# A change to a kernel

A Trainium2 kernel in raw Bass. Each change is traced through the code before it is run; then its result is given, and at the end why.

## The inputs

The reference program's inputs, by name, type and shape:

~~~text
L0_attn_hidden_states: float32 [16, 256, 128]
L0_attn_Wq: float32 [128, 128]
L0_attn_Wk: float32 [128, 128]
L0_attn_Wv: float32 [128, 128]
L0_attn_Wg: float32 [128, 128]
L0_attn_Wo: float32 [128, 128]
L0_attn_sk_w1: float32 [128, 16]
L0_attn_sk_w2: float32 [16, 256]
L0_attn_sk_b2: float32 [256]
L0_attn_sv_w1: float32 [128, 16]
L0_attn_sv_w2: float32 [16, 256]
L0_attn_sv_b2: float32 [256]
L0_attn_gnorm_w: float32 [32]
L0_ffn_router_ln_w: float32 [128]
L0_ffn_router_ln_b: float32 [128]
L0_ffn_router_w: float32 [128, 8]
L0_ffn_router_b: float32 [8]
L0_ffn_exp_ln_w: float32 [8, 128]
L0_ffn_exp_ln_b: float32 [8, 128]
L0_ffn_w1: float32 [8, 128, 512]
L0_ffn_b1: float32 [8, 512]
L0_ffn_w2: float32 [8, 512, 128]
L0_ffn_b2: float32 [8, 128]
L0_ffn_out_ln_w: float32 [128]
L0_ffn_out_ln_b: float32 [128]
L0_c: float32 [16, 128]
L0_wmod: float32 [128, 768]
~~~

## The kernel

This version passes the check below. Parts that the changes do not touch are left out, as marked.

~~~python
import numpy as np
from contextlib import ExitStack
import concourse.bass as bass
from concourse import mybir
F32 = mybir.dt.float32
BF16 = mybir.dt.bfloat16
U32 = mybir.dt.uint32
ACT = mybir.ActivationFunctionType
ALU = mybir.AluOpType
AX = mybir.AxisListType
P = 128
NB = 16
T = 256
D = 128
H = 4
HD = D // H
M = 64
LOW = 16
NE = 8
FF = 512
NC = FF // P
NT = NB * T // P
EPS = 1e-5
CLAMP = 32.0
# ... lines 25 to 31 stand in the diff
BTW = D + NC + 3
WBW = FF + BTW
# ... lines 34 to 39 stand in the diff
        def sb(name, shape, dt=F32):
            return ctx.enter_context(nc.sbuf_tensor(name, shape, dt))
# ... lines 42 to 44 left out
        banks = [ctx.enter_context(nc.psum_tensor(f"bank{i}", [P, 512], F32)) for i in range(8)]
        b3, b4, b5, b6, b7 = banks[3:]
        x_sb = sb("x_sb", [P, NT, D])
        Wq, Wqr, Wk, Wkr, Wv, Wg, Wo, Wog = [sb(n, [P, D]) for n in ("Wq", "Wqr", "Wk", "Wkr", "Wv", "Wg", "Wo", "Wog")]
# ... lines 49 to 51 left out
        ident = sb("ident", [P, P])
# ... lines 53 to 55 left out
        vec_rows = sb("vec_rows", [P, D])
        vecT = sb("vecT", [P, 96])
# ... lines 58 to 72 stand in the diff
        rlog = sb("rlog", [P, NT, NE])
        xe_dram = nc.dram_tensor("xe_dram", [PADROW + NE * P, RW], F32, kind="Internal").ap()
        wb_dram = nc.dram_tensor("wb_dram", [(NE + 1) * P, WBW], F32, kind="Internal").ap()
        top, topi = sb("top", [P, NT, 8]), sb("topi", [P, NT, 8], U32)
# ... lines 77 to 83 stand in the diff
        exp_i, row_i = sb("exp_i", [1, NS], I32), sb("row_i", [1, NS], I32)
        ctx = ExitStack()
        bt_sb = sb("bt_sb", [P, NE, BTW])
        padrow = sb("padrow", [P, 2 * NE, RW])
# ... lines 88 to 91 left out
        count_i, ntile, tend, jump = sb("count_i", [1, NE], I32), sb("ntile", [1, NE]), sb("tend", [1, NE]), sb("jump", [1, NE])
        past, exp_f, row_f, ebase = sb("past", [1, NE, NS]), sb("exp_f", [1, NS]), sb("row_f", [1, NS]), sb("ebase", [1, NE])
# ... lines 94 to 100 stand in the diff
        Qx = sb("Qx", [P, 2, H, T])
        qT = sb("qT", [P, T])
# ... lines 103 to 118 left out
        mx = sb("mx", [P, 2, H]); rsum = sb("rsum", [P, 2, H])
        lgs = sb("lgs", [P, 2, 2, H * M])
# ... lines 121 to 134 stand in the diff
        def need(eng, name, batch):
            if isinstance(batch, int) and not 0 <= batch < NB:
                return
            eng.wait_ge(S[name], batch + 1)
        def need_apart(eng, name, batch):
            eng.wait_ge(S["vec_tp"], 1)
            need(eng, name, batch)
        def live(batch):
            return not isinstance(batch, int) or 0 <= batch < NB
# ... lines 144 to 160 left out
        def put_pad(eng, e):
# ... lines 162 to 164 left out
            eng.dma_start(xe_dram[bass.ds(row, P), :], padrow[:, e, :]).then_inc(S["pad_st"], 16)
        block = ctx.enter_context(nc.Block())
        @block.sync
        def _(sp):
# ... lines 169 to 182 left out
            sp.dma_start(rbias[:], inp["router_b"].partition_broadcast(P)).then_inc(S["ld_w"], 16)
            sp.dma_start(x_sb[:, 4:NT, :], xv[:, 4:NT, :]).then_inc(S["ld_x"], 16)
            sp.dma_start(bt_sb[:, :, B2 - FF:B2 - FF + D], inp["b2"].rearrange("e d -> (e d)").partition_broadcast(P).rearrange("p (e d) -> p e d", e=NE)).then_inc(S["ld_b2"], 16)
            sp.dma_start(w2s[:], inp["w2"].rearrange("e (c p) d -> p e c d", p=P)).then_inc(S["ld_ffn"], 16)
            sp.wait_ge(S["mod_rdy"], 2)
            sp.dma_start(mod_dram, mod_rows[:]).then_inc(S["mod_st"], 16)
# ... lines 189 to 191 left out
            wv = wb_dram.rearrange("(e p) w -> p e w", p=P)
            sp.dma_start(wv[:, 0:NE, FF:WBW], bt_sb[:]).then_inc(S["wb_st"], 16)
# ... lines 194 to 204 stand in the diff
                    sp.dma_start(wb_dram[NE * P:(NE + 1) * P, 0:FF], inp["w1"][NE - 1]).then_inc(S["wb_st"], 16)
            pipeline(sp, iteration)
# ... lines 207 to 210 left out
            sp.wait_ge(S["xs_st"], 16 * NC2)
        N_QK, N_W = 6, 9
        @block.gpsimd
        def _(pool):
            def gate_step(a, k):
                need(pool, "sig_rdy", a)
                nc.gpsimd.tensor_tensor(gate[:, k, :], g_sb[:, k % 2, :], eg[:, k % 2, :], ALU.mult).then_inc(S["gate_rdy"], 1)
            nc.gpsimd.memset(ident[:], 1.0).then_inc(S["set_pool"], 1)
# ... lines 219 to 222 left out
            nc.gpsimd.affine_select(out=ident[:], in_=ident[:], compare_op=ALU.is_equal, fill=0.0, base=0,
                                    pattern=[[-1, P]], channel_multiplier=1).then_inc(S["set_pool"], 1)
            for n, hm in enumerate((headmean[:].rearrange("p (h c) -> p h c", h=H), headmask[:])):
                w = hm.shape[2]
                nc.gpsimd.affine_select(out=hm, in_=hm, compare_op=ALU.is_ge, fill=0.0, base=0,
                                        pattern=[[-HD, H], [0, w]], channel_multiplier=1).then_inc(S["set_pool"], 1)
                pool.wait_ge(S["set_pool"], 6 + 2 * n)
                nc.gpsimd.affine_select(out=hm, in_=hm, compare_op=ALU.is_ge, fill=0.0, base=HD - 1,
                                        pattern=[[HD, H], [0, w]], channel_multiplier=-1).then_inc(S["set_pool"], 1)
            small = dict(allow_small_or_imprecise_dtypes=True)
            nc.gpsimd.memset(padrow[:], 0.0)
            nc.gpsimd.memset(upper[:], -1.0)
# ... lines 235 to 242 stand in the diff
            nc.gpsimd.iota(iota_e[:], pattern=[[1, NE]], base=0, channel_multiplier=0, **small)
            nc.gpsimd.iota(bt_sb[:, :, EXPERT - FF], pattern=[[1, NE]], base=0, channel_multiplier=0, **small)
            nc.gpsimd.iota(iota_j[:], pattern=[[1, NS]], base=0, channel_multiplier=0, **small)
# ... lines 246 to 252 stand in the diff
                tile = 2 * batch + column // 2
                nc.gpsimd.indirect_dma_start(xe_dram, bass.IndirectOffsetOnAxis(slot[:, 4 * batch + column:4 * batch + column + 1], 0),
                                             xrow[:, tile, :], None).then_inc(S["xs_st"], 16)
# ... lines 256 to 259 left out
            def iteration(i, k):
                a, b, c, e, d = i, i - 1, i - 2, i - 3, i - 4
                kb, kc, ke, kd = (k - 1) % 4, (k - 2) % 4, (k - 3) % 4, (k - 4) % 4
# ... lines 263 to 267 left out
                if live(c):
                    pool.wait_ge(S[f"modb_ld{kc}"], slot_loads(c, kc))
# ... lines 270 to 276 stand in the diff
                    causal01(S_sb)
                    need_apart(pool, "s_copied", b)
                    causal2(S_sb, "s_masked")
                scatter_some(i, 0)
                if live(e):
                    need(pool, "ve2_rdy", e)
                    nc.gpsimd.tensor_tensor(rs2[:], ve2[:], halves[:], ALU.pow).then_inc(S["rstd2_rdy"], 1)
                if live(a):
                    need(pool, "ropemul_rdy", a)
                    need(pool, "s_mm", a - 2)
                    nc.gpsimd.tensor_tensor(qT[:], rot[:, k % 2, 0, :], rot[:, k % 2, 1, :], ALU.add).then_inc(S["q_rdy"], 1)
                if live(a):
                    need_apart(pool, "q_rdy", a)
                    for h in range(H):
                        nc.gpsimd.tensor_scalar(Qx[:, k % 2, h, :], qT[:], headmask[:, h, 0:1], 1.0, ALU.mult, ALU.mult)
# ... lines 292 to 299 stand in the diff
                    need_apart(pool, "a_copied01", c)
# ... lines 301 to 313 left out
            def causal2(buf, name):
                d = buf[:, 2, :].rearrange("p (h t) -> p h t", h=H)
                nc.gpsimd.affine_select(out=d, in_=d, compare_op=ALU.is_ge, fill=0.0, base=0, pattern=[[0, H], [1, P]],
                                        channel_multiplier=-1).then_inc(S[name], 1)
# ... lines 318 to 321 left out
        def _(act):
            act.wait_ge(S["set_zero"], 1)
            rows = ((R_C, NB, "c"), (R_LNW, NE, "exp_ln_w"), (R_LNB, NE, "exp_ln_b"), (R_B1, NE * NC, "b1"), (R_RW, 1, "router_ln_w"), (R_RB, 1, "router_ln_b"))
            for r, n, name in rows:
                src = inp[name] if n > 1 else inp[name].unsqueeze(0)
                if name == "b1":
                    src = src.rearrange("e (c p) -> (e c) p", p=P)
                act.dma_start(vec_rows[r:r + n, :], src).then_inc(S["ld_c" if name == "c" else "ld_rows"], 16)
            act.dma_start(vec_rows[R_GN:R_GN + 1, :].rearrange("o (h c) -> o h c", h=H),
                          inp["gnorm_w"].unsqueeze(0).unsqueeze(1).broadcast_to([1, H, HD])).then_inc(S["ld_rows"], 16)
            act.dma_start(wmod[:], inp["wmod"]).then_inc(S["ld_wmod"], 16)
            nc.scalar.preload_act_table_set("natural_log_exp_and_others")
            act.wait_ge(S["vec_rdy"], 1)
            nc.scalar.activation(cT[:, 1, :], cT[:, 0, :], ACT.Exp, scale=-1.0).then_inc(S["silu_e"], 1)
            for n, w2, bias in ((0, "sk_w2", "sk_b2"), (1, "sv_w2", "sv_b2")):
                act.dma_start(low2[n * LOW:(n + 1) * LOW, 2 * n:2 * n + 2, :],
                              inp[w2].rearrange("r (a c) -> r a c", a=2)).then_inc(S["low2_ld"], 16)
                act.dma_start(low2[2 * LOW:2 * LOW + 1, 2 * n:2 * n + 2, :],
                              inp[bias].unsqueeze(0).rearrange("o (a c) -> o a c", a=2)).then_inc(S["low2_ld"], 16)
            def iteration(i, k):
                a, b, c, e, d = i, i - 1, i - 2, i - 3, i - 4
                kb, kc, kd = (k - 1) % 4, (k - 2) % 4, (k - 4) % 4
                if live(b):
                    need(act, "wkT_tp", b)
                    need(act, "lg_mm", b - 2)
                    nc.scalar.copy(wk_tok[:, kb % 2, :, :], b3[:].rearrange("p (c n) -> p c n", c=2)).then_inc(S["wk_tok_rdy"], 1)
                if live(e):
                    need(act, "ms_mm", e)
                    need(act, "t1_rdy", e - 1)
                    nc.scalar.activation(rs[:], b6[:, 0:T], ACT.Ln, bias=eps_col).then_inc(S["rsln_rdy"], 1)
                    need(act, "rsln_rdy", e)
                    nc.scalar.activation(rs[:], rs[:], ACT.Exp, scale=-0.5).then_inc(S["rs_rdy"], 1)
                if live(b):
                    need(act, "z_rdy", b)
                    need(act, "rz_rdy", b - 1)
                    nc.scalar.activation(r0[:], z[:, kb % 2, :, :], ACT.Ln).then_inc(S["lnz_rdy"], 1)
                if live(b):
                    need(act, "lnz_rdy", b)
                    nc.scalar.activation(r0[:], r0[:], ACT.Exp, scale=-1.0).then_inc(S["r0_rdy"], 1)
                if live(a):
                    if isinstance(a, int) and a == 0:
                        act.wait_ge(S["mod_rdy"], 1)
                    need(act, "xT_tp", a)
                    need(act, "glt_mm", a - 2)
# ... lines 366 to 373 stand in the diff
                        last = nc.scalar.copy(S_sb[:, n, :], banks[n][:])
                    last.then_inc(S["s_copied01"], 1)
                    need(act, "s_mm", b)
                    nc.scalar.copy(S_sb[:, 2, :], banks[2][:]).then_inc(S["s_copied"], 1)
                if live(a):
                    need(act, "v_mm", a)
# ... lines 380 to 387 stand in the diff
                    nc.scalar.copy(lT[0:2 * LOW, k % 2, :], b3[0:2 * LOW, T:2 * T]).then_inc(S["lT_rdy"], 1)
                if live(a):
                    need(act, "gate_rdy", a - 2)
                    nc.scalar.copy(g_sb[:, k % 2, :], b3[:, 0:T])
                    nc.scalar.activation(eg[:, k % 2, :], b3[:, 0:T], ACT.Exp, scale=-1.0).then_inc(S["eg_rdy"], 1)
                if live(c):
                    need(act, "a_mm01", c)
                    need(act, "oT_mm", c - 2)
                    for n in range(2):
                        last = nc.scalar.copy(A_sb[:, n, :], banks[n][:])
# ... lines 398 to 403 stand in the diff
                if live(a):
                    need(act, "skv_mm", a)
                    need(act, "a_mm", a - 4)
                    nc.scalar.activation(wkT[:, k % 2, :, :], b4[:].rearrange("p (c n) -> p c n", c=2), ACT.Exp).then_inc(S["wkexp_rdy"], 1)
                    nc.scalar.activation(wvT[:, k, :, :], b5[:].rearrange("p (c n) -> p c n", c=2), ACT.Exp).then_inc(S["wexp_rdy"], 1)
                if live(c):
                    need(act, "oT_mm", c)
                    need(act, "ms_mm", c - 1)
                    nc.scalar.activation(sq[:], b7[:, 0:T], ACT.Square).then_inc(S["sq_rdy"], 1)
                if live(a):
                    need(act, "egc_rdy", a)
                    nc.scalar.activation(eg[:, k % 2, :], eg[:, k % 2, :], ACT.Ln, bias=1.0).then_inc(S["sigln_rdy"], 1)
                    need(act, "sigln_rdy", a)
                    nc.scalar.activation(eg[:, k % 2, :], eg[:, k % 2, :], ACT.Exp, scale=-1.0).then_inc(S["sig_rdy"], 1)
                if i == 0:
                    act.wait_ge(S["set_route"], 2)
                    act.dma_start(xe_dram[PADROW:PADROW + NE * P, :].rearrange("(n p) w -> p n w", p=P), padrow[:, NE:2 * NE, :]).then_inc(S["pad_fill"], 16)
# ... lines 421 to 424 left out
        def _(dve):
            chain = [0]
            def link(ins):
                chain[0] += 1
                ins.then_inc(S["dve_chain"], 1)
                dve.wait_ge(S["dve_chain"], chain[0])
# ... lines 431 to 445 left out
            nc.vector.tensor_copy(cT[:, 0, :], vecT[:, R_C:R_C + NB]).then_inc(S["vec_rdy"], 1)
            dve.wait_ge(S["silu_e"], 1)
            link(nc.vector.tensor_scalar(cT[:, 1, :], cT[:, 1, :], 1.0, None, ALU.add))
            link(nc.vector.reciprocal(cT[:, 2, :], cT[:, 1, :]))
# ... lines 450 to 469 stand in the diff
                return mark(last)
            def ln_moments(st, mv, ve, n):
# ... lines 472 to 474 left out
                nc.vector.tensor_scalar(ve[:], mv[:, :, 1], EPS, None, ALU.add).then_inc(S[f"ve{n}_rdy"], 1)
            def ln_stats(src2, st, mv, ve, n):
                sums = ln_sums(src2, st)
                dve.wait_ge(S["dve_chain"], sums)
                ln_moments(st, mv, ve, n)
            def normalize(dst2, src2, mv, r):
                for tile in range(2):
                    last = nc.vector.tensor_scalar(dst2[tile], src2[tile], mv[:, tile, 0:1], r[:, tile:tile + 1],
                                                   ALU.subtract, ALU.mult)
                return last
            def x_tile(b, tile):
# ... lines 486 to 496 stand in the diff
                for j in range(tiles.start, tiles.stop):
                    last = nc.vector.max_index(topi[:, j, :], top[:, j, :], rlog[:, j, :])
                link(last)
                if g >= 2:
# ... lines 501 to 510 stand in the diff
                else:
                    link(nc.vector.tensor_copy(seen[:, buf, :, 0], onehot[:, buf, :, 0]))
# ... lines 513 to 517 left out
            def place(g):
# ... lines 519 to 522 left out
                nc.vector.tensor_reduce(slot_f[:, 0:w], ranks[:, :, 0:w].rearrange("p e c -> p c e"), AX.X, ALU.add).then_inc(S["dve_chain"], 1)
                chain[0] += 1
# ... lines 525 to 531 stand in the diff
                        dve.wait_ge(S["ld_x0"], 16)
                    if isinstance(a, int) and a == 2:
                        dve.wait_ge(S["ld_x"], 16)
                    sums1 = ln_sums([x_tile(a, 0), x_tile(a, 1)], st1)
                if live(b):
# ... lines 537 to 540 left out
                    last.then_inc(S["z_rdy"], 1)
# ... lines 542 to 546 left out
                if live(e):
                    need(dve, "rs_rdy", e)
                    nc.vector.tensor_tensor(onT1[:], b7[:, 0:T], rs[:], ALU.mult).then_inc(S["t1_rdy"], 1)
                if live(e):
                    need(dve, "t1_rdy", e)
                    need(dve, "gate_rdy", e)
                    nc.vector.tensor_tensor(onT[:, ke % 2, :], onT1[:], gate[:, ke, :], ALU.mult).then_inc(S["on_rdy"], 1)
                if live(a):
                    need(dve, "rstd1_rdy", a)
                    need(dve, "xT_tp", a - 2)
                    normalize([xn[:, k % 2, t, :] for t in range(2)], [x_tile(a, 0), x_tile(a, 1)], mv1, rs1).then_inc(S["xn_rdy"], 1)
                    if isinstance(a, int) and a == 0:
                        modulation_rows()
# ... lines 560 to 566 stand in the diff
                        nc.vector.tensor_copy(bt_sb[:, :, LNW - FF], vecT[:, R_LNW:R_LNW + NE])
                        nc.vector.tensor_copy(bt_sb[:, :, LNB - FF], vecT[:, R_LNB:R_LNB + NE]).then_inc(S["bt_rdy"], 1)
# ... lines 569 to 572 left out
                if live(e):
                    need(dve, "out_mm", e)
                    xe = x_sb[:, bass.ds(e * 2, 2), :]
                    nc.vector.tensor_tensor(xe, xe, b7[:, 0:T].rearrange("p (c n) -> p c n", c=2), ALU.add).then_inc(S["x1_rdy"], 1)
                if live(c):
# ... lines 578 to 585 left out
                    last.then_inc(S["px_rdy"], 1)
# ... lines 587 to 589 left out
                if live(a):
# ... lines 591 to 595 left out
                    last.then_inc(S["ropemul_rdy"], 1)
                if live(b):
                    dve.wait_ge(S["dve_chain"], nu)
                    nc.vector.scalar_tensor_tensor(out=rz[:, kb % 2, :, :], in0=z[:, kb % 2, :, :], scalar=-2.0, in1=r0[:],
# ... lines 600 to 610 stand in the diff
                    need(dve, "rz_rdy", b)
# ... lines 612 to 620 stand in the diff
                    lgv = b6[:].rearrange("p (g m) -> p g m", m=M)
                    link(nc.vector.tensor_reduce(mx[:].rearrange("p c h -> p (c h)"), lgv, AX.X, ALU.max))
                    nc.vector.tensor_tensor(lgs[:, kb % 2, :, :].rearrange("p c (h m) -> p (c h) m", h=H), lgv,
                                            mx[:].rearrange("p c h -> p (c h)").unsqueeze(2).broadcast_to([P, 2 * H, M]),
                                            ALU.subtract).then_inc(S["lgsub_rdy"], 1)
# ... lines 626 to 634 stand in the diff
                    sums = mark(nc.vector.tensor_reduce(mx[:].rearrange("p c h -> p (c h)"),
                                                        lgs[:, kb % 2, :, :].rearrange("p c (h m) -> p (c h) m", h=H), AX.X, ALU.add))
# ... lines 637 to 640 left out
                if live(b):
                    dve.wait_ge(S["dve_chain"], sums)
                    nc.vector.reciprocal(rsum[:], mx[:]).then_inc(S["rsum_rdy"], 1)
# ... lines 644 to 649 left out
            nc.vector.tensor_copy(endrow[:], b6[0:1, 0:NE]).then_inc(S["endrow_rdy"], 1)
# ... lines 651 to 661 left out
            ts(row_i[:], row_f[:], float(P), None, ALU.mult).then_inc(S["table_rdy"], 1)
        @block.tensor
        def _(pe):
            mm, tp = nc.tensor.matmul, nc.tensor.transpose
            pe.wait_ge(S["set_pool"], 9)
            pe.wait_ge(S["set_route"], 2)
            pe.wait_ge(S["ld_c"], 16)
            pe.wait_ge(S["ld_rows"], 16 * 6)
            tp(b3[:, 0:P], vec_rows[:], ident[:]).then_inc(S["vec_tp"], 1)
# ... lines 671 to 677 stand in the diff
            pe.wait_ge(S["mod_rdy"], 1)
            def rank(g):
# ... lines 680 to 684 left out
                mm(o, upper[:], onehot[:, buf, :, 1:1 + w], start=False, stop=True).then_inc(S["rank_mm"], 1)
            def iteration(i, k):
                a, b, c, e, d = i, i - 1, i - 2, i - 3, i - 4
                kb, kc, ke, kd = (k - 1) % 4, (k - 2) % 4, (k - 3) % 4, (k - 4) % 4
                if live(b):
# ... lines 690 to 695 left out
                    last.then_inc(S["wkT_tp"], 1)
# ... lines 697 to 702 left out
                if live(e):
# ... lines 704 to 706 left out
                    mm(b6[:, 0:T], headmean[:], sq[:], start=True, stop=True).then_inc(S["ms_mm"], 1)
                if live(b):
# ... lines 709 to 711 left out
                    for n in range(2):
                        last = mm(banks[n][:], kk[:, 0:P], Qx[:, kb % 2, 2 * n:2 * n + 2, :], start=True, stop=True)
# ... lines 714 to 726 stand in the diff
                    for tile in range(2):
                        last = tp(b3[:, tile * P:(tile + 1) * P], xn[:, k % 2, tile, :], ident[:])
                    last.then_inc(S["xT_tp"], 1)
                if live(e):
# ... lines 731 to 737 left out
                    last.then_inc(S["out_mm"], 1)
                if live(c):
                    need(pe, "pnorm_rdy", c)
                    need(pe, "rsln_rdy", c - 1)
                    for pair in range(2):
                        for tile in range(2):
# ... lines 744 to 749 stand in the diff
                    hh = hT[:, k % 2, :]
                    for bank, w, wr in ((b4, Wq, Wqr), (b5, Wk, Wkr)):
# ... lines 752 to 769 stand in the diff
                if live(b):
                    need(pe, "s_masked", b)
                    need(pe, "wk_tok_rdy", b)
                    need(pe, "x1_rdy", e)
                    for pair in range(2):
                        for ch in range(2):
                            for half in range(2):
# ... lines 777 to 780 left out
                                    S_sb[:, 2, h * P:(h + 1) * P]
                                last = mm(o, w, r, start=ch == 0, stop=ch == 1)
# ... lines 783 to 789 stand in the diff
                    need(pe, "px_rdy", c)
# ... lines 791 to 793 left out
                    last.then_inc(S["a_mm01"], 1)
# ... lines 795 to 797 left out
                    last.then_inc(S["a_mm"], 1)
                if live(b):
# ... lines 800 to 805 left out
                    last.then_inc(S["lgtok_tp"], 1)
                if live(a):
# ... lines 808 to 811 left out
                    last.then_inc(S["skv_mm"], 1)
# ... lines 813 to 834 left out
        RING = dict(gath=4, wb=6, scat=6)
# ... lines 836 to 843 left out
        idxr = sb("idxr", [P, RING["scat"]], U32)
        xg = sb("xg", [P, RING["gath"], RW])
        wbg = sb("wbg", [P, RING["wb"], WBW])
# ... lines 847 to 878 left out
        def tiles(eng, step):
# ... lines 880 to 893 left out
                need_tile(sp, "idxr_rdy", 0, j - RING["gath"])
# ... lines 895 to 924 left out
                    need_tile(pool, "idxr_rdy", n, k - LAG_S)
# ... lines 926 to 977 left out
        def _(dve):
            n_ops = [0]
            def link(ins):
                n_ops[0] += 1
                ins.then_inc(S["f_ops"], 1)
                dve.wait_ge(S["f_ops"], n_ops[0])
# ... lines 984 to 992 left out
            def step(n, k):
                if has_tile(n, k - LAG_T):
                    kk = (k - LAG_T) % STEPS
                    g, r, s = kk % RING["gath"], kk % RING["wb"], kk % RING["scat"]
# ... lines 997 to 1004 stand in the diff
                    e = dve.value_load(at(exp_i, n, k - LAG_T), min_val=0, max_val=NE - 1)
                    need_tile(dve, "down_mm", n, k - LAG_T - 2)
                    nc.vector.tensor_copy(w2c[:, kk % 2], w2s[:, bass.ds(e, 1), :, :].squeeze(1)).then_inc(S["w2c_rdy"], 1)
                if has_tile(n, k - LAG_D):
# ... lines 1009 to 1011 left out
                    tt(y[:, kk % RING["scat"], :], down_bank[kk % 2][:, 0:D], wbg[:, kk % RING["wb"], B2:B2 + D], ALU.add).then_inc(S["y_rdy"], 1)
            def output_factors(n, b0, w):
                gv = gbb[:, bass.ds(b0, w), :]
                tt(outw[:, bass.ds(b0, w), :], gv, olw[:].unsqueeze(1).broadcast_to([P, w, D]), ALU.mult)
                tt(gv, gv, olb[:].unsqueeze(1).broadcast_to([P, w, D]), ALU.mult).then_inc(S["outb_rdy"], 1)
                dve.wait_ge(S["outb_rdy"], n)
                xv = x_sb[:, bass.ds(b0 * 2, 2 * w), :].rearrange("p (b c) d -> p b c d", c=2)
                tt(xv, xv, gv.unsqueeze(2).broadcast_to([P, w, 2, D]), ALU.add).then_inc(S["f_fin"], 1)
# ... lines 1020 to 1059 left out
        def _(pe):
            mm = nc.tensor.matmul
# ... lines 1062 to 1108 left out
~~~

## The check

Each version is built for the chip and then run in the instruction-level simulator with its race detector on. The run must end, and the outputs must be finite and agree with the reference within bounds. A version can fail by a data race, a semaphore race, a deadlock, NaN or inf, wrong values, a read of memory that it has not written, or a refusal by the build. The simulator fills memory that was never written with NaN and refuses most reads of bytes that still belong to an earlier tile. The race detector takes semaphore waits and drains, with what follows from them, as order. Queue order serves between TensorE's matmuls and transposes, except in the row-tile case below; on another engine it does not order a compute instruction's write after an earlier compute instruction's read, whatever the distance. It also counts as data races, when nothing orders them, two engines on one PSUM bank and 32-partition quadrant, reads included; two matmuls from different row tiles of one tiling mode into one bank and quadrant; and two Pool instructions in which different Q7 cores both read or both write the same 16 partitions, the cores being counted from each operand's start partition. A wait on an engine's compute instruction covers its earlier compute instructions. Most reads of SBUF or PSUM bytes last written under another tensor's name are refused, padding included.

## Change 1, to the kernel above

~~~diff
--- before.py
+++ after.py
@@ -25,7 +25,8 @@
 UNROLL = 4
 LAST_LAG = 4
 NC2 = 2 * NT
-RW = D + 3
+CODE = D + NE
+RW = CODE + 3
 REGION = 2 * NB * T
 PADROW = NE * REGION
 SPARE = P * NC2
@@ -34,6 +35,7 @@
 STEPS = 12
 NS = -(-(NC2 + NE - 1) // STEPS) * STEPS
 NROUND = NS // STEPS
+CMAX = 8
 GROUPS = [(b, b + 1) for b in range(0, NB - 2, 2)] + [(NB - 2,), (NB - 1,)]
 def build(nc, inp, out):
     with ExitStack() as ctx:
@@ -58,15 +60,18 @@
         cT = sb("cT", [P, 4, NB])
         wmod = sb("wmod", [P, 6 * D])
         saT, caT = sb("saT", [P, NB]), sb("caT", [P, NB])
-        mod_rows = sb("mod_rows", [NB, 4 * D])
+        mod_rows = sb("mod_rows", [NB, 2 * D])
         mod_tmp = sb("mod_tmp", [NB, 2, 2, D])
-        modb = sb("modb", [P, 4, 3 * D])
+        sbT, cbT = sb("sbT", [P, NB]), sb("cbT", [P, NB])
+        centre = sb("centre", [P, D + NE])
+        h3 = sb("h3", [P, 2, 2, D + NE])
+        modb = sb("modb", [P, 4, D])
         routw = sb("routw", [P, NE])
         routwg = sb("routwg", [P, NE])
-        mod_dram = nc.dram_tensor("mod_dram", [NB, 4 * D], F32, kind="Internal").ap()
+        mod_dram = nc.dram_tensor("mod_dram", [NB, 2 * D], F32, kind="Internal").ap()
         R_LNW, R_LNB, R_RW, R_RB, R_GN, R_C, R_B1 = 0, 8, 16, 17, 18, 32, 48
         NROW = R_B1 + NE * NC
-        GA, SB_, CB, GB = 0, 1, 2, 3
+        GA, GB = 0, 1
         B1, LNW, LNB, B2, EXPERT = FF, FF + NC, FF + NC + 1, FF + NC + 2, FF + NC + 2 + D
         w2s = sb("w2s", [P, NE, NC, D])
         rbias = sb("rbias", [P, NE])
@@ -77,7 +82,6 @@
         xrow = sb("xrow", [P, NT, RW])
         iota_e = sb("iota_e", [P, NE])
         ones_b, upper = sb("ones_b", [P, P], BF16), sb("upper", [P, P], BF16)
-        CMAX = 8
         onehot, seen = sb("onehot", [P, 2, NE, 1 + CMAX], BF16), sb("seen", [P, 2, NE, 1 + CMAX], BF16)
         region_base = sb("region_base", [P, NE, CMAX], BF16)
         I32 = mybir.dt.int32
@@ -94,7 +98,7 @@
         iota_j = sb("iota_j", [1, NS])
         mv1 = sb("mv1", [P, 2, 2]); st1 = sb("st1", [P, 2, 6]); ve1 = sb("ve1", [P, 2]); rs1 = sb("rs1", [P, 2])
         mv2 = sb("mv2", [P, 2, 2]); st2 = sb("st2", [P, 2, 6]); ve2 = sb("ve2", [P, 2]); rs2 = sb("rs2", [P, 2])
-        mv3 = sb("mv3", [P, 2, 2]); st3 = sb("st3", [P, 2, 6]); ve3 = sb("ve3", [P, 2]); rs3 = sb("rs3", [P, 2])
+        ve3 = sb("ve3", [P, 2]); rs3 = sb("rs3", [P, 2])
         xn = sb("xn", [P, 2, 2, D])
         hT = sb("hT", [P, 2, T])
         rot = sb("rot", [P, 2, 4, T])
@@ -121,14 +125,15 @@
         Px = sb("Px", [P, 2, H, T])
         sq = sb("sq", [P, T]); rs = sb("rs", [P, T]); onT1 = sb("onT1", [P, T]); onT = sb("onT", [P, 2, T])
         Wob = sb("Wob", [P, 2, D])
-        xn2 = sb("xn2", [P, 2, D]); h2 = sb("h2", [P, 2, D]); h2a = sb("h2a", [P, 2, D])
-        xhatT = sb("xhatT", [P, 2, T])
+        xn2 = sb("xn2", [P, 2, 2, D])
+        h2T = sb("h2T", [P, 2, T])
+        sq3, ss3 = sb("sq3", [P, 2, D]), sb("ss3", [P, 2, 2])
         names = """ld_x0 ld_x ld_qk ld_w ld_c ld_wmod ld_rows ld_ffn ld_b2 set_pool set_dve set_zero low2_ld vec_tp vec_rdy silu_e silu_rdy mod_mm mod_rdy mod_st q_rdy modb_ld0 modb_ld1 modb_ld2 modb_ld3
-            wkT_tp out_mm pT_tp s_mm s_mm01 a_mm01 wkexp_rdy wkclip_rdy s_copied01 a_copied01 xT_tp xhatT_tp qk_mm v_mm rlog_mm lg_mm a_mm glt_mm lgtok_tp oT_mm skv_mm ms_mm
-            lnz_rdy r0_rdy wk_tok_rdy s_copied hT_rdy xhatT_rdy v_rdy rlog_rdy a_copied lT_rdy eg_rdy sq_rdy wexp_rdy pexp_rdy
+            wkT_tp out_mm pT_tp s_mm s_mm01 a_mm01 wkexp_rdy wkclip_rdy s_copied01 a_copied01 xT_tp xn2T_tp qk_mm v_mm h3_mm h3_rdy lg_mm a_mm glt_mm lgtok_tp oT_mm skv_mm ms_mm
+            lnz_rdy r0_rdy wk_tok_rdy s_copied hT_rdy h2T_rdy v_rdy xrow_rdy sq3_rdy xn2_rdy a_copied lT_rdy eg_rdy sq_rdy wexp_rdy pexp_rdy
             rb_mm rb_rdy  rsln_rdy rs_rdy sigln_rdy sig_rdy
-              ve1_rdy xn_rdy px_rdy  rz_rdy x1_rdy   ve2_rdy   h2_rdy   ve3_rdy
-            xhat_rdy ropemul_rdy lg2_rdy  lgsub_rdy t1_rdy on_rdy  rsum_rdy clip_rdy z_rdy
+              ve1_rdy xn_rdy px_rdy  rz_rdy x1_rdy   ve2_rdy     ve3_rdy
+            ropemul_rdy lg2_rdy  lgsub_rdy t1_rdy on_rdy  rsum_rdy clip_rdy z_rdy
             set_route pad_fill pad_st endrow_rdy bt_rdy wb_st oh_rdy rank_mm slot_rdy xs_st tot_mm table_rdy
             rstd1_rdy gate_rdy wob_rdy rstd2_rdy s_masked rope_rdy rstd3_rdy a_masked egc_rdy pnorm_rdy dve_chain""".split()
         S = {n: sem(n) for n in names}
@@ -194,11 +199,11 @@
             sp.dma_start(wv[:, NE, FF:WBW], bt_sb[:, NE - 1, :]).then_inc(S["wb_st"], 16)
             def iteration(i, k):
                 if live(i):
-                    need(sp, "h2_rdy", i - 4)
+                    need(sp, "wob_rdy", i - 4)
                     if isinstance(i, int):
-                        src = mod_dram[i, 0:3 * D]
+                        src = mod_dram[i, 0:D]
                     else:
-                        src = mod_dram[bass.ds(i, 1), 0:3 * D].squeeze(0)
+                        src = mod_dram[bass.ds(i, 1), 0:D].squeeze(0)
                     sp.dma_start(modb[:, k, :], src.partition_broadcast(P)).then_inc(S[f"modb_ld{k}"], 16)
                 if i == 3:
                     sp.dma_start(wb_dram[0:NE * P, 0:FF], inp["w1"].rearrange("e p i -> (e p) i")).then_inc(S["wb_st"], 16)
@@ -235,8 +240,8 @@
             nc.gpsimd.memset(ones_b[:], 1.0)
             nc.gpsimd.memset(keep[:], 1.0).then_inc(S["set_route"], 1)
             pool.wait_ge(S["set_route"], 1)
-            nc.gpsimd.iota(padrow[:, :, D], pattern=[[2 * P, 2 * NE]], base=SPARE, channel_multiplier=2, **small)
-            nc.gpsimd.memset(padrow[:, :, D + 1], -1.0)
+            nc.gpsimd.iota(padrow[:, :, CODE], pattern=[[2 * P, 2 * NE]], base=SPARE, channel_multiplier=2, **small)
+            nc.gpsimd.memset(padrow[:, :, CODE + 1], -1.0)
             nc.gpsimd.affine_select(out=upper[:], in_=upper[:], compare_op=ALU.is_ge, fill=0.0, base=0,
                                     pattern=[[-1, P]], channel_multiplier=1)
             nc.gpsimd.memset(keep[:, :, 0], 0.0)
@@ -246,7 +251,7 @@
             nc.gpsimd.iota(ebase[:], pattern=[[REGION, NE]], base=1 - P, channel_multiplier=0, **small)
             nc.gpsimd.memset(onehot[:, 0, :, 0], 0.0)
             nc.gpsimd.iota(region_base[:], pattern=[[REGION // P, NE], [0, CMAX]], base=0, channel_multiplier=0, **small)
-            nc.gpsimd.iota(xrow[:, :, D], pattern=[[2, NT]], base=0, channel_multiplier=NC2, **small).then_inc(S["set_route"], 1)
+            nc.gpsimd.iota(xrow[:, :, CODE], pattern=[[2, NT]], base=0, channel_multiplier=NC2, **small).then_inc(S["set_route"], 1)
             def scatter(batch, column):
                 g = group_ending(batch) if group_ending(batch) is not None else group_ending(batch + 1)
                 pool.wait_ge(S["slot_rdy"], g + 1)
@@ -270,7 +275,7 @@
                     if isinstance(c, int) and c == 0:
                         pool.wait_ge(S["vec_rdy"], 2)
                     need(pool, "out_mm", c - 2)
-                    nc.gpsimd.tensor_tensor(Wob[:, kc % 2, :], Wog[:], modb[:, kc, GA * D:(GA + 1) * D],
+                    nc.gpsimd.tensor_tensor(Wob[:, kc % 2, :], Wog[:], modb[:, kc, :],
                                             ALU.mult).then_inc(S["wob_rdy"], 1)
                 if live(b):
                     need_apart(pool, "s_copied01", b)
@@ -292,8 +297,9 @@
                     nc.gpsimd.tensor_tensor(kT[:, k % 2, :], rot[:, k % 2, 2, :], rot[:, k % 2, 3, :],
                                             ALU.add).then_inc(S["rope_rdy"], 1)
                 scatter_some(i, 1)
-                if live(e):
-                    need(pool, "ve3_rdy", e)
+                if live(d):
+                    need(pool, "ve3_rdy", d)
+                    need(pool, "xrow_rdy", d - 1)
                     nc.gpsimd.tensor_tensor(rs3[:], ve3[:], halves[:], ALU.pow).then_inc(S["rstd3_rdy"], 1)
                 scatter_some(i, 2)
                 if live(c):
@@ -366,8 +372,10 @@
                     nc.scalar.activation(hT[:, k % 2, :], b3[:, 0:T], ACT.Identity, bias=saT[:, bass.ds(a, 1)],
                                          scale=caT[:, bass.ds(a, 1)]).then_inc(S["hT_rdy"], 1)
                 if live(d):
-                    need(act, "xhatT_tp", d)
-                    nc.scalar.copy(xhatT[:, kd % 2, :], b3[:, T:2 * T]).then_inc(S["xhatT_rdy"], 1)
+                    need(act, "xn2T_tp", d)
+                    nc.scalar.activation(h2T[:, kd % 2, :], b3[:, T:2 * T], ACT.Identity, bias=sbT[:, d:d + 1], scale=cbT[:, d:d + 1]).then_inc(S["h2T_rdy"], 1)
+                    need(act, "h3_mm", d)
+                    nc.scalar.copy(h3[:, d % 2], b3[:, 0:2 * (D + NE)].rearrange("p (c n) -> p c n", c=2)).then_inc(S["h3_rdy"], 1)
                 if live(b):
                     need(act, "s_mm01", b)
                     for n in range(2):
@@ -380,8 +388,9 @@
                     need(act, "oT_mm", a - 4)
                     nc.scalar.copy(v_tok[:, k, :, :], b3[:, 0:T].rearrange("p (c n) -> p c n", c=2)).then_inc(S["v_rdy"], 1)
                 if live(d):
-                    need(act, "rlog_mm", d)
-                    nc.scalar.copy(rlog[:, bass.ds(d * 2, 2), :], b3[:, T:T + 2 * NE].rearrange("p (c n) -> p c n", c=2)).then_inc(S["rlog_rdy"], 1)
+                    for t in range(2):
+                        last = nc.scalar.activation(sq3[:, t, :], h3[:, d % 2, t, 0:D], ACT.Square, accum_out=ss3[:, d % 2, t:t + 1])
+                    last.then_inc(S["sq3_rdy"], 1)
                 if live(a):
                     need(act, "glt_mm", a)
                     need(act, "skv_mm", a - 2)
@@ -398,6 +407,11 @@
                     last.then_inc(S["a_copied01"], 1)
                     need(act, "a_mm", c)
                     nc.scalar.copy(A_sb[:, 2, :], banks[2][:]).then_inc(S["a_copied"], 1)
+                if live(d):
+                    need(act, "rstd3_rdy", d)
+                    for t in range(2):
+                        last = nc.scalar.activation(xrow[:, 2 * d + t, 0:D + NE], h3[:, d % 2, t, :], ACT.Copy, scale=rs3[:, t:t + 1])
+                    last.then_inc(S["xrow_rdy"], 1)
                 if live(b):
                     need(act, "lgsub_rdy", b)
                     nc.scalar.activation(lgs[:, kb % 2, :, :], lgs[:, kb % 2, :, :], ACT.Exp).then_inc(S["pexp_rdy"], 1)
@@ -450,20 +464,20 @@
             nc.vector.tensor_tensor(cT[:, 3, :], cT[:, 0, :], cT[:, 2, :], ALU.mult).then_inc(S["silu_rdy"], 1)
             dve.wait_ge(S["mod_mm"], 1)
             nc.vector.tensor_copy(saT[:], b3[:, 0:NB])
+            nc.vector.tensor_copy(sbT[:], b3[:, 2 * NB:3 * NB])
+            nc.vector.tensor_scalar(cbT[:], b3[:, 3 * NB:4 * NB], 1.0, None, ALU.add)
             nc.vector.tensor_scalar(caT[:], b3[:, NB:2 * NB], 1.0, None, ALU.add).then_inc(S["mod_rdy"], 1)
             def modulation_rows():
-                for n, m in ((0, GA), (1, GB)):
-                    g = b7[0:NB, m * D:(m + 1) * D]
+                for m in (GA, GB):
+                    n, g = m, b7[0:NB, 3 * m * D:(3 * m + 1) * D]
                     link(nc.vector.tensor_copy(mod_tmp[:, n, 0, :], g))
                     link(nc.vector.scalar_tensor_tensor(out=mod_tmp[:, n, 1, :], in0=mod_tmp[:, n, 0, :], scalar=-1.0,
                                                         in1=mod_tmp[:, n, 0, :], op0=ALU.mult, op1=ALU.max))
                     nc.vector.tensor_scalar(mod_tmp[:, n, 1, :], mod_tmp[:, n, 1, :], 0.25, None, ALU.max)
                     link(nc.vector.tensor_scalar(mod_tmp[:, n, 0, :], mod_tmp[:, n, 0, :], 0.0, 2.0, ALU.is_ge, ALU.mult))
-                    nc.vector.scalar_tensor_tensor(out=mod_rows[:, m * D:(m + 1) * D], in0=mod_tmp[:, n, 0, :], scalar=-1.0,
-                                                   in1=mod_tmp[:, n, 1, :], op0=ALU.add, op1=ALU.mult)
-                nc.vector.tensor_copy(mod_rows[:, SB_ * D:(SB_ + 1) * D], b7[0:NB, SB_ * D:(SB_ + 1) * D])
-                nc.vector.tensor_scalar(mod_rows[:, CB * D:(CB + 1) * D], b7[0:NB, CB * D:(CB + 1) * D], 1.0, None,
-                                        ALU.add).then_inc(S["mod_rdy"], 1)
+                    last = nc.vector.scalar_tensor_tensor(out=mod_rows[:, m * D:(m + 1) * D], in0=mod_tmp[:, n, 0, :], scalar=-1.0,
+                                                          in1=mod_tmp[:, n, 1, :], op0=ALU.add, op1=ALU.mult)
+                last.then_inc(S["mod_rdy"], 1)
             def ln_sums(src2, st):
                 for tile in range(2):
                     last = nc.vector.bn_stats(st[:, tile, :], src2[tile])
@@ -486,11 +500,11 @@
                 return x_sb[:, bass.ds(b * 2 + tile, 1), :].squeeze(1) if not isinstance(b, int) else x_sb[:, b * 2 + tile, :]
             def choose(g):
                 tiles, n, buf, w = group_tiles(g), columns(g) // 2, g % 2, columns(g)
-                dve.wait_ge(S["rlog_rdy"], GROUPS[g][-1] + 1)
+                dve.wait_ge(S["xrow_rdy"], GROUPS[g][-1] + 1)
                 if g == 0:
                     dve.wait_ge(S["rb_rdy"], 1)
                     dve.wait_ge(S["set_route"], 2)
-                link(nc.vector.tensor_tensor(rlog[:, tiles, :], rlog[:, tiles, :], rbias[:].unsqueeze(1).broadcast_to([P, n, NE]), ALU.add))
+                link(nc.vector.tensor_tensor(rlog[:, tiles, :], xrow[:, tiles, D:D + NE], rbias[:].unsqueeze(1).broadcast_to([P, n, NE]), ALU.add))
                 for j in range(tiles.start, tiles.stop):
                     last = nc.vector.max(top[:, j, :], rlog[:, j, :])
                 link(last)
@@ -501,10 +515,10 @@
                     dve.wait_ge(S["rank_mm"], g - 1)
                 if g >= 1:
                     nc.vector.tensor_copy(onehot[:, buf, :, 0], seen[:, 1 - buf, :, columns(g - 1)])
-                link(nc.vector.tensor_copy(xrow[:, tiles, D + 1:D + 3], topi[:, tiles, 0:2]))
+                link(nc.vector.tensor_copy(xrow[:, tiles, CODE + 1:CODE + 3], topi[:, tiles, 0:2]))
                 link(nc.vector.tensor_tensor(onehot[:, buf, :, 1:1 + w].rearrange("p e (t k) -> p e t k", k=2),
                                              iota_e[:].unsqueeze(2).unsqueeze(3).broadcast_to([P, NE, n, 2]),
-                                             xrow[:, tiles, D + 1:D + 3].unsqueeze(1).broadcast_to([P, NE, n, 2]), ALU.is_equal))
+                                             xrow[:, tiles, CODE + 1:CODE + 3].unsqueeze(1).broadcast_to([P, NE, n, 2]), ALU.is_equal))
                 if w == CMAX:
                     scanned = [t[:].rearrange("p e c -> p (e c)") if t is keep else t[:, buf].rearrange("p e c -> p (e c)") for t in (seen, keep, onehot)]
                     nc.vector.tensor_tensor_scan(scanned[0], scanned[1], scanned[2], 0.0, ALU.mult, ALU.add).then_inc(S["oh_rdy"], 1)
@@ -525,7 +539,7 @@
                 dve.wait_ge(S["dve_chain"], chain[0])
                 nc.vector.tensor_copy(slot[:, c0:c0 + w], slot_f[:, 0:w]).then_inc(S["slot_rdy"], 1)
             def iteration(i, k):
-                a, b, c, e = i, i - 1, i - 2, i - 3
+                a, b, c, e, d = i, i - 1, i - 2, i - 3, i - 4
                 kb, kc, ke = (k - 1) % 4, (k - 2) % 4, (k - 3) % 4
                 if live(a):
                     if isinstance(a, int) and a == 0:
@@ -560,7 +574,9 @@
                         dve.wait_ge(S["ld_w"], 16 * N_W)
                         nc.vector.tensor_scalar(Wog[:], Wo[:], vecT[:, R_GN:R_GN + 1], None, ALU.mult)
                         nc.vector.tensor_scalar(routwg[:], routw[:], vecT[:, R_RW:R_RW + 1], None, ALU.mult).then_inc(S["vec_rdy"], 1)
+                        nc.vector.tensor_scalar(centre[:, 0:D], ident[:], -1.0 / D, None, ALU.add).then_inc(S["vec_rdy"], 1)
                         dve.wait_ge(S["rb_mm"], 1)
+                        nc.vector.tensor_copy(centre[:, D:D + NE], b6[:, NE:2 * NE])
                         nc.vector.tensor_tensor(rbias[:], b6[:, 0:NE], rbias[:], ALU.add).then_inc(S["rb_rdy"], 1)
                         dve.wait_ge(S["set_route"], 2)
                         nc.vector.tensor_copy(bt_sb[:, :, 0:NC], vecT[:, R_B1:R_B1 + NE * NC].rearrange("p (e c) -> p e c", c=NC))
@@ -600,11 +616,8 @@
                                                    op0=ALU.add, op1=ALU.mult).then_inc(S["rz_rdy"], 1)
                 if live(e):
                     need(dve, "rstd2_rdy", e)
-                    link(normalize([xn2[:, t, :] for t in range(2)], [x_tile(e, 0), x_tile(e, 1)], mv2, rs2))
-                    cb = modb[:, ke, CB * D:(CB + 1) * D].unsqueeze(1).broadcast_to([P, 2, D])
-                    sbb = modb[:, ke, SB_ * D:(SB_ + 1) * D].unsqueeze(1).broadcast_to([P, 2, D])
-                    link(nc.vector.tensor_tensor(h2a[:], xn2[:], cb, ALU.mult))
-                    nc.vector.tensor_tensor(h2[:], h2a[:], sbb, ALU.add).then_inc(S["h2_rdy"], 1)
+                    need(dve, "xn2T_tp", e - 2)
+                    normalize([xn2[:, e % 2, t, :] for t in range(2)], [x_tile(e, 0), x_tile(e, 1)], mv2, rs2).then_inc(S["xn2_rdy"], 1)
                 if live(b):
                     need(dve, "lg_mm", b)
                     need(dve, "lgtok_tp", b - 2)
@@ -612,9 +625,9 @@
                     nc.vector.scalar_tensor_tensor(out=lg2[:, kb % 2, :, :], in0=b7[:].rearrange("p (c n) -> p c n", c=2),
                                                    scalar=-float(HD) ** -0.5, in1=rz[:, kb % 2, 0:2, :],
                                                    op0=ALU.mult, op1=ALU.mult).then_inc(S["lg2_rdy"], 1)
-                if live(e):
-                    need_apart(dve, "h2_rdy", e)
-                    ln_stats([h2[:, t, :] for t in range(2)], st3, mv3, ve3, 3)
+                if live(d):
+                    need(dve, "sq3_rdy", d)
+                    nc.vector.tensor_scalar(ve3[:], ss3[:, d % 2, :], 1.0 / D, EPS, ALU.mult, ALU.add).then_inc(S["ve3_rdy"], 1)
                 if live(b):
                     need(dve, "lgtok_tp", b)
                     need(dve, "pT_tp", b - 2)
@@ -626,9 +639,6 @@
                 if live(a):
                     need(dve, "eg_rdy", a)
                     nc.vector.tensor_scalar(eg[:, k % 2, :], eg[:, k % 2, :], 1e18, 0.0, ALU.min, ALU.max).then_inc(S["egc_rdy"], 1)
-                if live(e):
-                    need(dve, "rstd3_rdy", e)
-                    normalize([xrow[:, 2 * e + t, 0:D] for t in range(2)], [h2[:, t, :] for t in range(2)], mv3, rs3).then_inc(S["xhat_rdy"], 1)
                 if live(b):
                     need(dve, "pexp_rdy", b)
                     need(dve, "pnorm_rdy", b - 1)
@@ -671,7 +681,8 @@
             pe.wait_ge(S["silu_rdy"], 1)
             pe.wait_ge(S["ld_wmod"], 16)
             mm(b3[:, 0:NB], wmod[:, 0:D], cT[:, 3, :], start=True, stop=True)
-            mm(b3[:, NB:2 * NB], wmod[:, D:2 * D], cT[:, 3, :], start=True, stop=True)
+            for n, m in ((1, 1), (2, 3), (3, 4)):
+                mm(b3[:, n * NB:(n + 1) * NB], wmod[:, m * D:(m + 1) * D], cT[:, 3, :], start=True, stop=True)
             mm(b7[0:NB, :], cT[:, 3, :], wmod[:, 2 * D:6 * D], start=True, stop=True).then_inc(S["mod_mm"], 1)
             pe.wait_ge(S["ld_qk"], 16 * N_QK)
             pe.wait_ge(S["set_dve"], 1)
@@ -714,13 +725,11 @@
                     last.then_inc(S["s_mm01"], 1)
                     mm(banks[2][:], kk[:, P:T], Qx[:, kb % 2, :, P:T], start=True, stop=True).then_inc(S["s_mm"], 1)
                 if live(d):
-                    need(pe, "xhat_rdy", d)
+                    need(pe, "xn2_rdy", d)
                     need(pe, "wk_tok_rdy", b)
-                    if isinstance(d, int):
-                        need(pe, "rlog_rdy", d - 1)
                     for tile in range(2):
-                        last = tp(b3[:, T + tile * P:T + (tile + 1) * P], xrow[:, 2 * d + tile, 0:D], ident[:])
-                    last.then_inc(S["xhatT_tp"], 1)
+                        last = tp(b3[:, T + tile * P:T + (tile + 1) * P], xn2[:, d % 2, tile, :], ident[:])
+                    last.then_inc(S["xn2T_tp"], 1)
                 if live(a):
                     need(pe, "xn_rdy", a)
                     need(pe, "wk_tok_rdy", b)
@@ -744,6 +753,12 @@
                             last = tp(b6[:, pair * T + tile * P:pair * T + (tile + 1) * P],
                                       lgs[:, kc % 2, tile, pair * P:(pair + 1) * P], ident[:])
                     last.then_inc(S["pT_tp"], 1)
+                if live(d):
+                    need(pe, "hT_rdy", a)
+                    need(pe, "h2T_rdy", d)
+                    for tile in range(2):
+                        last = mm(b3[:, tile * (D + NE):(tile + 1) * (D + NE)], h2T[:, kd % 2, tile * P:(tile + 1) * P], centre[:], start=True, stop=True)
+                    last.then_inc(S["h3_mm"], 1)
                 if live(a):
                     need(pe, "hT_rdy", a)
                     need(pe, "wexp_rdy", a - 1)
@@ -752,18 +767,14 @@
                         mm(bank[:, 0:T], w[:], hh, start=True, stop=True)
                         last = mm(bank[:, T:2 * T], wr[:], hh, start=True, stop=True)
                     last.then_inc(S["qk_mm"], 1)
-                if live(d):
-                    need(pe, "xhatT_rdy", d)
-                    for tile in range(2):
-                        last = mm(b3[:, T + tile * NE:T + (tile + 1) * NE], xhatT[:, kd % 2, tile * P:(tile + 1) * P], routwg[:],
-                                  start=True, stop=True)
-                    last.then_inc(S["rlog_mm"], 1)
                 if live(a):
                     if isinstance(a, int) and a == 0:
                         pe.wait_ge(S["ld_w"], 16 * N_W)
                         pe.wait_ge(S["low2_ld"], 64)
-                        mm(b6[:, 0:NE], vecT[:, R_RB:R_RB + 1].broadcast_to([P, P]), routw[:], start=True, stop=True).then_inc(S["rb_mm"], 1)
-                    need(pe, "xhatT_rdy", d)
+                        mm(b6[:, 0:NE], vecT[:, R_RB:R_RB + 1].broadcast_to([P, P]), routw[:], start=True, stop=True)
+                        pe.wait_ge(S["vec_rdy"], 3)
+                        mm(b6[:, NE:2 * NE], centre[:, 0:D], routwg[:], start=True, stop=True).then_inc(S["rb_mm"], 1)
+                    need(pe, "h3_rdy", d)
                     for tile in range(2):
                         last = mm(b3[:, tile * D:(tile + 1) * D], hT[:, k % 2, tile * P:(tile + 1) * P], Wv[:], start=True, stop=True)
                     last.then_inc(S["v_mm"], 1)
@@ -783,7 +794,7 @@
                     last.then_inc(S["lg_mm"], 1)
                 if live(a):
                     need(pe, "v_rdy", a)
-                    need(pe, "rlog_rdy", d)
+                    need(pe, "h3_rdy", d)
                     mm(b3[0:2 * LOW, T:2 * T], low1[:], hT[:, k % 2, :], start=True, stop=True)
                     mm(b3[:, 0:T], Wg[:], hT[:, k % 2, :], start=True, stop=True).then_inc(S["glt_mm"], 1)
                 if live(c):
@@ -997,8 +1008,8 @@
                     need_ring(dve, "scat", n, k - LAG_T - RING["scat"])
                     need_ring(dve, "wb", n, k - LAG_T)
                     need_ring(dve, "gath", n, k - LAG_T)
-                    nc.vector.scalar_tensor_tensor(out=idxr[:, s:s + 1], in0=xg[:, g, D + 1:D + 2], scalar=wbg[:, r, EXPERT:EXPERT + 1],
-                                                   in1=xg[:, g, D:D + 1], op0=ALU.not_equal, op1=ALU.add).then_inc(S["idxr_rdy"], 1)
+                    nc.vector.scalar_tensor_tensor(out=idxr[:, s:s + 1], in0=xg[:, g, CODE + 1:CODE + 2], scalar=wbg[:, r, EXPERT:EXPERT + 1],
+                                                   in1=xg[:, g, CODE:CODE + 1], op0=ALU.not_equal, op1=ALU.add).then_inc(S["idxr_rdy"], 1)
                     need_tile(dve, "up_mm", n, k - LAG_T - 2)
                     need_tile(dve, "tile_tp", n, k - LAG_T)
                     ts(xgT[:, kk % 2, :], tile_bank[kk % 2][:, 0:P], wbg[:, r, LNW:LNW + 1], wbg[:, r, LNB:LNB + 1], ALU.mult, ALU.add).then_inc(S["xgT_rdy"], 1)
~~~

### Trace

1. Hunks in order.
- Constants: `CODE = D + NE = 136`, `RW = 139`; `CMAX` moves up.
- Buffers: `mod_rows`/`mod_dram` become 2*D wide and `modb` D wide. New are `sbT`, `cbT`, `centre` [P,136], `h3` [P,2,2,136], `xn2` (double), `h2T`, `sq3`, `ss3`. Gone are `h2`, `h2a`, `xhatT`, `mv3`, `st3`.
- Semaphores: `xn2T_tp`, `h3_mm`, `h3_rdy`, `h2T_rdy`, `xrow_rdy`, `sq3_rdy`, `xn2_rdy` replace `xhat*`, `rlog*`, `h2_rdy`.
- SP: the `modb` load waits on `wob_rdy`.
- Pool: code columns move to `CODE`; `Wob` takes all of `modb`; `rs3` moves from e to d and waits on `xrow_rdy` of d-1.
- ACT: h2T from b3; copy b3[:,0:272] to `h3`; Square into `sq3`/`ss3`; scaled copy into `xrow`.
- DVE: setup of `sbT`, `cbT`, `centre`; xn2 at e; `ve3` at d; `choose` reads `xrow[..., D:D+NE]`.
- PE: two more modulation matmuls; a transpose of `xn2`; h3 matmul into b3[:,0:272]; a centring matmul in b6[:,8:16]; `need(pe, "rlog_rdy", d - 1)` is removed.
- Expert phase: indices `D` become `CODE`.

2. Setup. Are the new names written before their reads? `sbT` and `cbT` come before `caT`, whose increment makes `mod_rdy` 1. ACT waits for that at a = 0, so h2T at d = 0 is covered. The four matmuls fill b3[:,0:64], and NB = 16 gives slices 0, 16, 32, 48, which match the reads. `modulation_rows` takes b7 columns 0 and 384 for m = 0 and 1: the moving operand is `wmod[:, 2D:6D]`, so these are chunks 2 and 5, and sbT and cbT take chunks 3 and 4. Consistent.

3. `vec_rdy`. Values run 1 (cT), 2 (routwg), 3 (centre). Pool waits for 2, PE for 3 before `mm(b6[:, NE:2 * NE], centre[:, 0:D], routwg[:]...)`. All three come from DVE, in order. `centre[:, D:]` is written after `rb_mm`, before the increment of `rb_rdy`; PE first reads it at i = 4, after many waits on later DVE instructions. The second `start=True` clears bits over b6 but leaves the data of columns 0:8, as the Trainium skill's PSUM page says of `first_mm`. This closes.

4. `ve3`, `rs3`, `ss3` reuse. Pool `rs3` at d waits `ve3_rdy` d and `xrow_rdy` d-1, so the prior ACT reads of `rs3` are done. DVE rewrites `ve3` at d+1 after `sq3_rdy` d+1, which ACT raises only past its wait on `rstd3_rdy` d. The same chain covers `ss3`. Nothing open here.

5. `modb`. Slot k is reloaded for batch i after `wob_rdy` of i-4; the only remaining reader is the `Wob` multiply. The reuse is safe.

6. `xn2`. DVE writes `xn2[:, e % 2]` after `xn2T_tp` of e-2; the transpose at d waits `xn2_rdy` d. `h2T[:, kd % 2]` is rewritten two batches later, after `xn2T_tp`, which PE issues behind the older h3 matmul. Closed.

7. `h3` within ACT. ACT writes `nc.scalar.copy(h3[:, d % 2], ...)` with `h3_rdy`, then reads `h3[:, d % 2, t, 0:D]` for Square. Is there an ACT wait between them that implies the copy? Elsewhere ACT waits for its own product (`need(act, "rsln_rdy", e)`, `need(act, "lnz_rdy", b)`), and the check takes waits and drains as order. For a middle trip, i = 8, d = 4: between the two stands `need(act, "v_mm", a)`, and PE issues v_mm after `need(pe, "h3_rdy", d)`. So that trip is ordered.

8. The last trips of the same pair. At i = 16, a = 16 is not live, so the `v_mm` block is skipped. b = 15 is live: ACT waits `s_mm01` and `s_mm` of 15, both issued by PE before `h3_mm`, so neither implies the copy. At i = 17, 18 and 19, b is 16 or more and that block is gone too. For d = 13, 14 and 15 the Square follows the copy with no wait at all, and for d = 12 with none that covers it. No line between them, all printed, waits on `h3_rdy`. The Trainium skill's VectorE page warns of stale same-engine reads without a semaphore, including a ScalarE accumulator output used as the next operand; here too a read after a write is left unordered.

9. Bank b3 around the removed wait. The h3 matmul writes b3[:,0:272], read by the ACT copy; the next transpose writes b3[:,256:512]. Columns 256:272 overlap, and the bank is shared regardless. What orders the transpose of d after the copy of d-1? In middle trips, `need(pe, "h3_rdy", d)` before v_mm of the same iteration does.

10. Tail by hand. At i = 16 and 17, c = 14 and 15 are live: ACT copies `A_sb` after its h3 copy, and the later oT step, whose lines are partly left out, appears to need those copies; that probably orders the next trip. At i = 18 c = 16 is dead. PE does `out_mm` for e = 15, then the transpose, then `h3_mm` of d = 14; the printed a, b and c blocks behind it are all dead. At i = 19 PE waits `xn2_rdy` 15 and `wk_tok_rdy` of 18, which `need` returns from. `xn2_rdy` 15 comes from DVE at i = 18, which waited `rstd2_rdy` 15 and `xn2T_tp` 13, and stands ahead of DVE's `sq3_rdy` 14 wait. None implies `h3_rdy` 14. So PE's transpose for d = 15 into b3 is unordered with ACT's read of b3 for d = 14. The removed `rlog_rdy` d-1 wait, in the d block itself, covered this. A rank step in a left-out line could add a wait, but a choice that rests on batch 13 would not cover it.

11. Remaining places. `xrow[:, 2*d+t, 0:136]` by ACT and 136:139 by Pool and DVE are disjoint; scatters follow `slot_rdy`, behind `choose` and its `xrow_rdy` wait. ACT writes SBUF and reads PSUM legally; `h3` matmul N = 136 fits one bank twice over (272 of 512). The `accum_out` slices are [P,1] fp32. The mean of the centred product is zero, so `ss3 / D + EPS` is the variance. `sq3` is never read. No fault of value appears.

12. Weighing. Two faults of one kind remain: ACT's Square over an h3 copy that no wait covers at d = 12 to 15, and PE's transpose of batch 15 against ACT's read of b3 for batch 14. The first is settled by printed lines on every schedule. Values might still come out right in simulation, but the detector is expected to report the missing order, so a data race is the forecast.

Verdict before the run: it fails with a data race (chance of passing: 7 in 100).

### Result

The version failed with a data race.

~~~text
RaceCondition: Single-core race (core 0)
READ(h3) without proper synchronization with prior op WRITE(h3) which is Activation instruction #424, but this READ is only synchronized with Activation instructions through #423.
Prior Instruction I-1903 : ACT TensorCopy wait:S[h3_mm]>=13 out=[dt.float32@h3_set:[[544, 128], [1, 272]]] in=[dt.float32@bank3_set:[[512, 128], [1, 272]]]  update:S[h3_rdy]++1
Current Instruction I-1909 : ACT Activation out=[dt.float32@sq3_set:[[256, 128], [1, 128]], dt.float32@ss3_set:[[4, 128], [1, 1]]] in=[dt.float32@h3_set:[[544, 128], [1, 128]], 0, 1, 0] func=ActivationFunctionType.Square 
  F
~~~

## Trying a fix

Steps 7 and 8 found this: the message's WRITE is #424, the copy for `h3_mm` >= 13 (d = 12), and its READ, I-1909, is the Square with no covering wait. Step 10's unguarded b3 transpose is the same slip. Both need `h3_rdy`.

~~~diff
--- before.py
+++ after.py
@@ -389,4 +389,5 @@
                     nc.scalar.copy(v_tok[:, k, :, :], b3[:, 0:T].rearrange("p (c n) -> p c n", c=2)).then_inc(S["v_rdy"], 1)
                 if live(d):
+                    need(act, "h3_rdy", d)
                     for t in range(2):
                         last = nc.scalar.activation(sq3[:, t, :], h3[:, d % 2, t, 0:D], ACT.Square, accum_out=ss3[:, d % 2, t:t + 1])
@@ -727,4 +728,5 @@
                 if live(d):
                     need(pe, "xn2_rdy", d)
+                    need(pe, "h3_rdy", d - 1)
                     need(pe, "wk_tok_rdy", b)
                     for tile in range(2):
~~~

ACT now waits for its own copy before Square on every trip, and PE waits for the copy of d-1 before it transposes d into b3. Both counts are raised by instructions already issued, so neither wait should deadlock, and no space is added. The remaining risk is the tail from i = 16, which the stopped run did not finish, above all `choose` for the last groups, whose call sites are left out, and the expert phase. Chance of passing: 80 in 100.

The patched version passed the check.

The patched version passed; it was not run on a chip. The wait before Square cures the reported race and keeps the whole change. It holds Square until the copy has finished. No run tested the PE hunk alone. "Step 10's unguarded b3 transpose is the same slip" is a guess at left-out lines: that pair is PE's write after ACT's read, not a same-engine read after write, and "need" is unproven for it.

## Why change 1 failed

Deciding rule, from the message and the check: a read needs a wait or a drain, direct or through other engines, that covers the write, and ACT queue order does not count. Before the change this pair did not exist; in the changed version `need(act, "v_mm", a)` covered it by accident for i = 4 to 15.

Chip: not run. The Trainium skill's VectorE page reports stale reads between two instructions of one engine with no semaphore between them; whether this copy and Square would meet one was not measured.

The trace in hindsight. The forecast was right. Steps 7 and 8 decided it; step 8 includes d = 12, the trip reported.

Step 10 has the order wrong in "PE does `out_mm` for e = 15, then the transpose": the code prints the transpose of d first, then `out_mm`, then `h3_mm`. Its "PE's transpose for d = 15 into b3 is unordered" does not follow from the printed lines: it rests on left-out lines, such as those of the rank step, where a wait may cover the pair. The second of step 12's "Two faults" is no better founded. The failing run stopped before that trip, and the patched version has a wait there, so neither run settles it.

To carry over. When a software-pipelined kernel gains a same-engine write then read, run the drain trips too: a wait inside another stage's `if live(a)` block disappears there, so the pair needs a wait or a drain that covers it on every trip, its own or another that stays.
